# A change to a kernel

A Trainium2 kernel in Tile. Each change is traced through the code before it is run; then its result is given, and at the end why.

## The inputs

The reference program's inputs, by name, type and shape:

~~~text
x: float32 [8, 256, 512]
ctx_2048: float32 [8, 256, 512]
L0_xattn_Wq: float32 [512, 512]
L0_xattn_Wk: float32 [128, 512]
L0_xattn_Wv: float32 [128, 512]
L0_xattn_Wfc: float32 [512, 512]
L0_xattn_bfc: float32 [512]
L0_ffn_gate_weight: float32 [8, 512]
L0_ffn_gate_w: float32 [8, 352, 512]
L0_ffn_up_w: float32 [8, 352, 512]
L0_ffn_down_w: float32 [8, 512, 352]
L0_ffn_sh_gate_w: float32 [704, 512]
L0_ffn_sh_up_w: float32 [704, 512]
L0_ffn_sh_down_w: float32 [512, 704]
~~~

## The kernel

This version passes the check below.

~~~python
from contextlib import ExitStack
import concourse.bass as bass
import concourse.tile as tile
from concourse import mybir
from concourse.masks import make_identity
from concourse._compat import with_exitstack
F32 = mybir.dt.float32
I32 = mybir.dt.int32
ENG = mybir.EngineType
AF = mybir.ActivationFunctionType
ALU = mybir.AluOpType
AX = mybir.AxisListType
P = 128
B, S, D = 8, 256, 512
NT = B * S
NTT = NT // P
NC = D // P
QC = S // P
H, KVH, HD = 32, 8, 16
GH = H // KVH
NG = KVH // 4
KA = HD + 1
N_EXP, F = 8, 352
FS = 704
N_SH = FS // F
FCH = [(0, 128), (128, 128), (256, 96)]
TB = 512
NTB = NT // TB
TOP_K = 2
S_R = NT + P
N_TILE = TOP_K * NT // P - 1 + N_EXP
W = 528
W_ID = D + N_EXP
EPS = 1e-5
PSUM = bass.MemoryType.PSUM
PAUSE = 0.01, False
@with_exitstack
def xattn_ffn(
    ctx: ExitStack,
    tc: tile.TileContext,
    x: bass.AP,
    ctxT: bass.AP,
    wq: bass.AP,
    wkv: bass.AP,
    wfc: bass.AP,
    bfc: bass.AP,
    wgate: bass.AP,
    wsg: bass.AP,
    wsd: bass.AP,
    wgu: bass.AP,
    wd: bass.AP,
    out: bass.AP,
):
    nc = tc.nc
    ctx.enter_context(tc.manual_schedule(engines={ENG.PE, ENG.Activation, ENG.DVE, ENG.SP}))
    keep = ctx.enter_context(tc.tile_pool(name="keep", bufs=1))
    dram = ctx.enter_context(tc.tile_pool(name="dram", bufs=1, space=bass.MemoryType.DRAM))
    ps_m = ctx.enter_context(tc.tile_pool(name="ps_m", bufs=3, space=PSUM))
    right = ctx.enter_context(ExitStack())
    left = ctx.enter_context(ExitStack())
    ident = keep.tile([P, P], F32, name="ident")
    make_identity(nc, ident)
    t_exp = keep.tile([P, N_TILE], I32, name="t_exp")
    t_row = keep.tile([P, N_TILE], I32, name="t_row")
    t_one = keep.tile([P, N_TILE, N_EXP], F32, name="t_one")
    rows = dram.tile([N_EXP * S_R + P, W], F32, name="rows")
    feed = Shared(right, tc, ps_m, wsg, wsd, out)
    tail = attention(
        left, tc, ps_m, feed, x, ctxT, wq, wkv, wfc, bfc, wgate, out, ident,
        rows, t_exp, t_row, t_one,
    )
    left.close()
    routed(ctx, tc, ps_m, wgu, wd, ident, rows, t_exp, t_row, t_one, out, tail, right)
class Shared:
    TOTAL = (6 * 2 + 2 * 3) * 1.72
    def __init__(self, ph, tc, ps_m, wsg, wsd, out):
        self.nc, self.ps_m, self.wsg, self.wsd, self.out = tc.nc, ps_m, wsg, wsd, out
        wp = ph.enter_context(tc.tile_pool(name="wsh", bufs=1, side="right"))
        self.sums = ph.enter_context(tc.tile_pool(name="sums", bufs=2, side="right"))
        self.act = ph.enter_context(tc.tile_pool(name="act", bufs=1, side="right"))
        self.work = ph.enter_context(tc.tile_pool(name="sg", bufs=2, side="right"))
        self.gu = [
            [wp.tile([P, NC, F], F32, name=f"{n}{e}") for n in ("gate", "up")] for e in range(N_SH)
        ]
        self.down = [wp.tile([P, len(FCH), D], F32, name=f"wsd{e}") for e in range(N_SH)]
        self.hT, self.acc = {}, {}
    def load(self):
        nc = self.nc
        for e in range(N_SH):
            for k in range(2):
                nc.sync.dma_start(self.gu[e][k], self.wsg[e, :, k])
        for e in range(N_SH):
            nc.sync.dma_start(self.down[e], self.wsd[e])
    def pieces(self, b):
        nc, ps_m = self.nc, self.ps_m
        hT = self.hT.pop(b)
        act = self.act.tile([P, N_SH, len(FCH), S], F32, tag="act", name=f"act{b}")
        for e in range(N_SH):
            for fc, (f0, fn) in enumerate(FCH):
                ps = ps_m.tile([P, 2, S], F32, tag="m", name=f"gu{b}_{e}_{fc}")
                for i in range(2):
                    for c in range(NC):
                        nc.tensor.matmul(
                            ps[:fn, i],
                            lhsT=self.gu[e][i][:, c, f0 : f0 + fn],
                            rhs=hT[:, c],
                            start=(c == 0),
                            stop=(c == NC - 1),
                        )
                    if i == 0:
                        yield 1.72, True
                sg = self.work.tile([P, S], F32, tag="sg", name=f"sg{b}_{e}_{fc}")
                nc.scalar.activation(sg[:fn], ps[:fn, 0], AF.Tanh, scale=0.5)
                nc.vector.scalar_tensor_tensor(
                    sg[:fn], sg[:fn], 1.0, ps[:fn, 0], ALU.add, ALU.mult
                )
                nc.vector.scalar_tensor_tensor(
                    act[:fn, e, fc], sg[:fn], 0.5, ps[:fn, 1], ALU.mult, ALU.mult
                )
                yield 1.72, False
        acc = self.acc.pop(b)
        for q in range(QC):
            ps = ps_m.tile([P, D], F32, tag="m", name=f"o{b}_{q}")
            for e in range(N_SH):
                for fc, (_, fn) in enumerate(FCH):
                    nc.tensor.matmul(
                        ps,
                        lhsT=act[:fn, e, fc, q * P : (q + 1) * P],
                        rhs=self.down[e][:fn, fc],
                        start=(e == 0 and fc == 0),
                        stop=(e == N_SH - 1 and fc == len(FCH) - 1),
                    )
                    if (e, fc) in ((0, 1), (1, 0)):
                        yield 1.72, True
            nc.vector.tensor_add(acc[q], ps, acc[q])
            t0 = (b * QC + q) * P
            nc.sync.dma_start(self.out[t0 : t0 + P, :], acc[q])
            yield 1.72, False
class Filler:
    def __init__(self, *stages):
        self.stages = [[g, total, 0.0, ahead] for g, total, ahead in stages]
        self.credit = 0.0
        self.last, self.open = None, False
    def total(self):
        return sum(s[1] for s in self.stages)
    def step(self):
        s = self.last
        if not self.open:
            others = [t for t in self.stages if t is not self.last]
            s = min(others or self.stages, key=lambda t: t[2] / (t[1] * t[3]))
        piece = next(s[0], None)
        if piece is None:
            self.stages.remove(s)
            return
        cost, self.open = piece
        s[2] += cost
        self.credit -= cost
        self.last = s
    def fill(self, amount):
        self.credit += amount
        while self.stages and self.credit > 0:
            self.step()
    def drain(self):
        self.fill(1e9)
class Copies:
    def __init__(self, nc):
        self.by = {"ACT": nc.scalar.copy, "DVE": nc.vector.tensor_copy}
        self.free = "ACT"
    def __call__(self, dst, src):
        self.by[self.free](dst, src)
def routed(ctx, tc, ps_m, wgu, wd, ident, rows, t_exp, t_row, t_one, out, tail, right):
    nc = tc.nc
    weights = ctx.enter_context(tc.tile_pool(name="weights", bufs=1, reuse_waits="tile"))
    early = ctx.enter_context(tc.tile_pool(name="early", bufs=2, reuse_waits="tile"))
    ps_g = ctx.enter_context(tc.tile_pool(name="ps_g", bufs=2, space=PSUM, reuse_waits="tile"))
    ps_y = ctx.enter_context(tc.tile_pool(name="ps_y", bufs=1, space=PSUM, reuse_waits="tile"))
    wgu_all = weights.tile([P, N_EXP, NC, 2 * F], F32, name="wgu_all")
    wd_all = weights.tile([P, N_EXP, len(FCH), D], F32, name="wd_all")
    because = "worked out on the chip, at most N_EXP - 1 and N_EXP * S_R"
    def value(table, i, engine, top):
        return nc.values_load(
            table[0:1, i : i + 1],
            engines=(engine,),
            min_val=0,
            max_val=top,
            skip_runtime_bounds_check_because=because,
        )
    def up_weights(e):
        nc.sync.dma_start(wgu_all[:, e], wgu[e])
    def down_weights(e):
        nc.sync.dma_start(wd_all[:, e], wd[e])
    xs, xTs, acts, aTs, exps, w1s, ids = {}, {}, {}, {}, {}, {}, {}
    def load(i):
        first = value(t_row, i, ENG.SP, N_EXP * S_R)
        xs[i] = early.tile([P, W], F32, tag="xs", bufs=3, name=f"xs{i}")
        nc.sync.dma_start(xs[i], rows[bass.ds(first, P), :])
    def turn(i):
        row = xs.pop(i)
        ps = ps_m.tile([P, NC, P], F32, tag="m", name=f"rx{i}")
        for c in range(NC):
            nc.tensor.transpose(ps[:, c], row[:, c * P : (c + 1) * P], ident)
        xTs[i] = early.tile([P, NC, P], F32, tag="xT", name=f"rxT{i}")
        nc.scalar.copy(xTs[i], ps)
        wt = early.tile([P, N_EXP], F32, tag="wt", name=f"rw{i}")
        nc.vector.tensor_mul(wt, row[:, D : D + N_EXP], t_one[:, i])
        w1s[i] = early.tile([P, 1], F32, tag="w1", bufs=5, name=f"rw1_{i}")
        nc.vector.tensor_reduce(w1s[i], wt, AX.X, ALU.add)
        ids[i] = early.tile([P, 1], I32, tag="id", bufs=6, name=f"rid{i}")
        nc.vector.tensor_copy(ids[i], row[:, W_ID : W_ID + 1].bitcast(I32))
    def up(i):
        e = exps[i] = value(t_exp, i, ENG.PE, min(i, N_EXP - 1))
        seen = wgu_all[:, : min(i + 1, N_EXP)]
        gu = [ps_g.tile([P, F], F32, tag=f"g{k}", name=f"rg{i}_{k}") for k in range(2)]
        xT = xTs.pop(i)
        for k in range(2):
            for c in range(NC):
                w = seen[:, bass.ds(e, 1), c, k * F : (k + 1) * F]
                nc.tensor.matmul(
                    gu[k],
                    lhsT=xT[:, c],
                    rhs=w.rearrange("p o f -> p (o f)"),
                    start=(c == 0),
                    stop=(c == NC - 1),
                )
        sg = work.tile([P, F], F32, tag="sg", name=f"rsg{i}")
        nc.scalar.activation(sg, gu[0], AF.Silu)
        acts[i] = work.tile([P, F], F32, tag="act", name=f"ract{i}")
        nc.vector.tensor_mul(acts[i], gu[1], sg)
    def turn_act(i):
        a = acts.pop(i)
        ps = ps_m.tile([P, len(FCH), P], F32, tag="m", name=f"ra{i}")
        for fc, (f0, fn) in enumerate(FCH):
            nc.tensor.transpose(ps[:fn, fc], a[:, f0 : f0 + fn], ident)
        aT = aTs[i] = work.tile([P, len(FCH), P], F32, tag="aT", name=f"raT{i}")
        nc.vector.tensor_copy(aT[:, :2], ps[:, :2])
        nc.vector.tensor_copy(aT[: FCH[2][1], 2], ps[: FCH[2][1], 2])
    def down(i):
        e = exps.pop(i)
        seen = wd_all[:, : min(i + 1, N_EXP)]
        o = ps_y.tile([P, D], F32, tag="y", name=f"ro{i}")
        aT = aTs.pop(i)
        for fc, (_, fn) in enumerate(FCH):
            w = seen[:fn, bass.ds(e, 1), fc]
            nc.tensor.matmul(
                o,
                lhsT=aT[:fn, fc],
                rhs=w.rearrange("p o d -> p (o d)"),
                start=(fc == 0),
                stop=(fc == len(FCH) - 1),
            )
        y = work.tile([P, D], F32, tag="y", bufs=3, name=f"ry{i}")
        nc.vector.tensor_scalar(y, o, w1s.pop(i), None, ALU.mult)
        nc.gpsimd.indirect_dma_start(
            out=out,
            out_offset=bass.IndirectOffsetOnAxis(ap=ids.pop(i), axis=0),
            in_=y,
            in_offset=None,
            compute_op=ALU.add,
        )
    up_weights(0)
    up_weights(1)
    advance(tail, 3)
    load(0)
    load(1)
    down_weights(0)
    down_weights(1)
    up_weights(2)
    down_weights(2)
    advance(tail, 12)
    turn(0)
    for _ in tail:
        pass
    right.close()
    work = ctx.enter_context(
        tc.tile_pool(name="rwork", bufs=2, side="right", reuse_waits="tile")
    )
    for i in range(N_TILE + 2):
        if i + 2 < N_TILE:
            load(i + 2)
        if i + 3 < N_EXP:
            up_weights(i + 3)
            down_weights(i + 3)
        if i + 1 < N_TILE:
            turn(i + 1)
        if i < N_TILE:
            up(i)
        if 0 <= i - 2:
            down(i - 2)
        if 0 <= i - 1 < N_TILE:
            turn_act(i - 1)
def advance(stage, n):
    for _ in range(n):
        next(stage)
def attention(
    ph, tc, ps_m, feed, x, ctxT, wq, wkv, wfc, bfc, wgate, out, ident,
    rows, t_exp, t_row, t_one,
):
    nc = tc.nc
    cp = ph.enter_context(tc.tile_pool(name="aconst", bufs=1))
    p1 = ph.enter_context(tc.tile_pool(name="p1", bufs=1))
    p2 = ph.enter_context(tc.tile_pool(name="p2", bufs=2))
    p3 = ph.enter_context(tc.tile_pool(name="p3", bufs=3))
    small = ph.enter_context(tc.tile_pool(name="small", bufs=2))
    late = ph.enter_context(tc.tile_pool(name="late", bufs=1))
    ps_s = ph.enter_context(tc.tile_pool(name="ps_s", bufs=1, space=PSUM))
    ps_av = ph.enter_context(tc.tile_pool(name="ps_av", bufs=1, space=PSUM))
    nc.scalar.preload_act_table_set("exp_and_others")
    before = late.tile([P, P], F32, name="before")
    ones = late.tile([P, P], F32, name="ones")
    nc.gpsimd.memset(ones, 1.0)
    nc.gpsimd.affine_select(
        out=before,
        in_=ones,
        compare_op=ALU.is_gt,
        fill=0.0,
        base=0,
        pattern=[[1, P]],
        channel_multiplier=-1,
    )
    numbers = late.tile([P, N_EXP + NTT], I32, name="numbers")
    nc.gpsimd.iota(numbers[:, :N_EXP], pattern=[[S_R, N_EXP]], base=0, channel_multiplier=0)
    nc.gpsimd.iota(numbers[:, N_EXP:], pattern=[[P, NTT]], base=0, channel_multiplier=1)
    number_f = late.tile([P, 1], F32, name="number_f")
    nc.vector.tensor_copy(number_f, numbers[:, N_EXP : N_EXP + 1])
    first = late.tile([P, N_EXP], F32, name="first")
    nc.vector.tensor_copy(first, numbers[:, :N_EXP])
    count = late.tile([P, N_EXP], F32, name="count")
    nc.gpsimd.memset(count, 0.0)
    empty = late.tile([P, W], F32, name="empty")
    nc.gpsimd.memset(empty, 0.0)
    nc.gpsimd.iota(
        empty[:, W_ID : W_ID + 1].bitcast(I32), pattern=[[0, 1]], base=NT, channel_multiplier=1
    )
    mhalf = late.tile([P, QC], F32, name="mhalf")
    nc.gpsimd.memset(mhalf, -0.5)
    lower = late.tile([P, N_EXP, N_EXP], F32, name="lower")
    nc.gpsimd.memset(lower, 1.0)
    nc.gpsimd.affine_select(
        out=lower,
        in_=lower,
        compare_op=ALU.is_gt,
        fill=0.0,
        base=0,
        pattern=[[1, N_EXP], [-1, N_EXP]],
        channel_multiplier=0,
    )
    nm = [cp.tile([P, NG, GH, P], F32, name=f"nm{qc}") for qc in range(QC)]
    for t in nm:
        nc.gpsimd.memset(t, 0.0)
    vs = [cp.tile([P, QC, KVH, 32], F32, name=f"v{i}") for i in range(3)]
    for t in vs:
        nc.gpsimd.memset(t, 1.0)
    qtok = [cp.tile([P, NG * GH, 4, 32], F32, name=f"qtok{qc}") for qc in range(QC)]
    for t in qtok:
        nc.gpsimd.memset(t, 0.0)
    ktok = cp.tile([P, QC, KVH, 32], F32, name="ktok")
    nc.gpsimd.memset(ktok, 1.0)
    def load_tiles(pool, b, key):
        tiles = []
        for q in range(QC):
            t = pool.tile([P, D], F32, tag=f"{key}{q}", bufs=2, name=f"{key}{b}_{q}")
            nc.sync.dma_start(t, x[(b * QC + q) * P : (b * QC + q + 1) * P, :])
            tiles.append(t)
        return tiles
    def load_batch(b):
        xt = load_tiles(p2, b, "x")
        cT = p2.tile([P, NC, S], F32, tag="cT", name=f"cT{b}")
        nc.sync.dma_start(cT, ctxT[b])
        return xt, cT
    loaded = {0: load_batch(0)}
    wkv_sb = cp.tile([P, NC, 2 * KVH * HD], F32, name="wkv_sb")
    nc.sync.dma_start(wkv_sb, wkv)
    wq_sb = cp.tile([P, NC, D], F32, name="wq_sb")
    nc.sync.dma_start(wq_sb, wq)
    loaded[1] = load_batch(1)
    bfc_sb = cp.tile([P, D], F32, name="bfc_sb")
    nc.sync.dma_start(bfc_sb, bfc.partition_broadcast(P))
    wg_sb = cp.tile([P, NC, N_EXP], F32, name="wg_sb")
    nc.sync.dma_start(wg_sb, wgate)
    wfc_sb = cp.tile([P, NC, D], F32, name="wfc_sb")
    nc.sync.dma_start(wfc_sb, wfc)
    nc.sync.dma_start(out[NT:, :], empty[:, :D])
    nc.sync.dma_start(rows[N_EXP * S_R :, :], empty)
    def layernorm(tiles, b, key, width):
        mv = small.tile([P, QC, 2], F32, tag=f"mv{key}", name=f"mv{key}{b}")
        for q in range(QC):
            st = small.tile([P, 6], F32, tag="st", name=f"st{key}{b}_{q}")
            nc.vector.bn_stats(st, tiles[q])
            nc.vector.bn_aggr(mv[:, q], st)
        rstd = small.tile([P, QC], F32, tag=f"rstd{key}", name=f"rstd{key}{b}")
        nc.vector.tensor_scalar(rstd, mv[:, :, 1], EPS, None, ALU.add)
        nc.gpsimd.tensor_tensor(rstd, rstd, mhalf, ALU.pow)
        normed = []
        for q in range(QC):
            n = small.tile([P, width], F32, tag=f"row{key}", name=f"ln{key}{b}_{q}")
            nc.vector.tensor_scalar(
                n[:, :D], tiles[q], mv[:, q, 0:1], rstd[:, q : q + 1], ALU.subtract, ALU.mult
            )
            normed.append(n)
        return normed
    def transposed(row, dst, name):
        ps = ps_m.tile([P, NC, P], F32, tag="m", name=name)
        for c in range(NC):
            nc.tensor.transpose(ps[:, c], row[:, c * P : (c + 1) * P], ident)
        copy(dst, ps)
    copy = Copies(nc)
    qTs, kTs, os_ = {}, {}, {}
    def project(b):
        xt, cT = loaded.pop(b)
        normed = layernorm(xt, b, "a", D)
        v = vs[b % 3]
        ps = ps_m.tile([P, QC, 2, KVH, HD], F32, tag="m", name=f"pkv{b}")
        for kc in range(QC):
            for c in range(NC):
                nc.tensor.matmul(
                    ps[:, kc].rearrange("p o g d -> p (o g d)"),
                    lhsT=cT[:, c, kc * P : (kc + 1) * P],
                    rhs=wkv_sb[:, c],
                    start=(c == 0),
                    stop=(c == NC - 1),
                )
            if kc == 0:
                yield 1.72, True
        copy(ktok[:, :, :, 1:KA], ps[:, :, 0])
        copy(v[:, :, :, :HD], ps[:, :, 1])
        yield 1.72, False
        xT = p1.tile([P, NC, S], F32, tag="xT", name=f"xT{b}")
        for q in range(QC):
            transposed(normed[q], xT[:, :, q * P : (q + 1) * P], f"tx{b}_{q}")
            yield 0.44, False
        kT = p3.tile([P, NG, S], F32, tag="kT", name=f"kT{b}")
        kTs[b] = kT
        ps = ps_m.tile([P, NG, S], F32, tag="m", name=f"tk{b}")
        for G in range(NG):
            for kc in range(QC):
                nc.tensor.transpose(
                    ps[:, G, kc * P : (kc + 1) * P],
                    ktok[:, kc, 4 * G : 4 * G + 4].rearrange("p r d -> p (r d)"),
                    ident,
                )
        copy(kT, ps)
        yield 0.44, False
        for qc in range(QC):
            ps = ps_m.tile([P, NG * GH * 4, HD], F32, tag="m", name=f"pq{b}_{qc}")
            for c in range(NC):
                nc.tensor.matmul(
                    ps.rearrange("p h d -> p (h d)"),
                    lhsT=xT[:, c, qc * P : (qc + 1) * P],
                    rhs=wq_sb[:, c],
                    start=(c == 0),
                    stop=(c == NC - 1),
                )
                if c == 1:
                    yield 1.72, True
            to = qtok[qc].rearrange("p g r d -> p (g r) d")
            copy(to[:, :, 1:KA], ps)
            yield 1.72, False
        qT = p3.tile([P, NG, GH, S], F32, tag="qT", name=f"qT{b}")
        qTs[b] = qT
        for qc in range(QC):
            for G in range(NG):
                ps = ps_m.tile([P, GH, P], F32, tag="m", name=f"tq{b}_{qc}_{G}")
                for j in range(GH):
                    nc.tensor.transpose(
                        ps[:, j], qtok[qc][:, G * GH + j].rearrange("p r d -> p (r d)"), ident
                    )
                copy(qT[:, G, :, qc * P : (qc + 1) * P], ps)
                yield 0.44, False
    def maxima(b):
        qT, kT = qTs[b], kTs[b]
        def place(G, j0):
            ps = ps_m.tile([P, 2, S], F32, tag="m", name=f"tn{b}_{G}_{j0}")
            for j in range(2):
                for qc in range(QC):
                    nc.tensor.transpose(
                        ps[:, j, qc * P : (qc + 1) * P], nm[qc][:, G, j0 + j], ident
                    )
            nc.vector.tensor_add(qT[:, G, j0 : j0 + 2], ps, qT[:, G, j0 : j0 + 2])
        ready = []
        for G in range(NG):
            for j0 in range(0, GH, 2):
                for qc in range(QC):
                    ps = ps_s.tile([P, 4, 2, S], F32, tag="s", name=f"s1_{b}_{G}_{qc}_{j0}")
                    for j in range(2):
                        for r in range(4):
                            band = slice(32 * r, 32 * r + KA)
                            nc.tensor.matmul(
                                ps[:, r, j],
                                lhsT=qT[band, G, j0 + j, qc * P : (qc + 1) * P],
                                rhs=kT[band, G],
                                start=True,
                                stop=True,
                            )
                    to = nm[qc][:, G, j0 : j0 + 2].rearrange("p j (r x) -> p r j x", x=32)
                    nc.vector.tensor_reduce(to[:, :, :, 0], ps, AX.X, ALU.max, negate=True)
                    yield
                    if ready:
                        place(*ready.pop())
                    yield
                ready.append((G, j0))
        place(*ready.pop())
    def softmax(b):
        qT, kT, v = qTs.pop(b), kTs.pop(b), vs[b % 3]
        o = [p2.tile([P, D], F32, tag=f"o{qc}", bufs=1, name=f"o{b}_{qc}") for qc in range(QC)]
        os_[b] = o
        avs_ = {}
        def values(G, j0, kc, ex):
            if kc == 0:
                avs_[G, j0] = ps_av.tile([P, 2, S], F32, tag="av", name=f"av{b}_{G}_{j0}")
            av = avs_[G, j0]
            for r in range(4):
                nc.tensor.matmul(
                    av[32 * r : 32 * r + 32],
                    lhsT=v[:, kc, 4 * G + r],
                    rhs=ex[:, r],
                    start=(kc == 0),
                    stop=(kc == QC - 1),
                )
            if kc == QC - 1:
                sb = p2.tile([P, 2, S], F32, tag="avs", name=f"avs{b}_{G}_{j0}")
                nc.vector.tensor_copy(sb, av)
                return G, j0, sb
        def divide(G, j0, sb):
            ps = ps_m.tile([P, QC, 2, 4, 32], F32, tag="m", name=f"to{b}_{G}_{j0}")
            for qc in range(QC):
                for j in range(2):
                    nc.tensor.transpose(
                        ps[:, qc, j].rearrange("p r d -> p (r d)"),
                        sb[:, j, qc * P : (qc + 1) * P],
                        ident,
                    )
            rec = small.tile([P, QC, 2, 4, 1], F32, tag="rec", name=f"rec{b}_{G}_{j0}")
            nc.vector.reciprocal(rec, ps[:, :, :, :, HD : HD + 1])
            half = D // NG
            for qc in range(QC):
                to = o[qc][:, G * half : (G + 1) * half].rearrange(
                    "p (r j d) -> p j r d", r=4, j=GH
                )
                nc.vector.tensor_mul(
                    to[:, j0 : j0 + 2],
                    ps[:, qc, :, :, :HD],
                    rec[:, qc].to_broadcast([P, 2, 4, HD]),
                )
        behind, done = [], []
        for G in range(NG):
            for j0 in range(0, GH, 2):
                for kc in range(QC):
                    ps = ps_s.tile([P, 4, 2, S], F32, tag="s", name=f"s2_{b}_{G}_{kc}_{j0}")
                    for r in range(4):
                        band = slice(32 * r, 32 * r + KA)
                        nc.tensor.matmul(
                            ps[:, r],
                            lhsT=kT[band, G, kc * P : (kc + 1) * P],
                            rhs=qT[band, G, j0 : j0 + 2],
                            start=True,
                            stop=True,
                        )
                    ex = p2.tile([P, 4, 2, S], F32, tag="ex", name=f"ex{b}_{G}_{kc}_{j0}")
                    nc.scalar.activation(ex, ps, AF.Exp, scale=HD**-0.5)
                    yield
                    if done:
                        divide(*done.pop())
                    if behind:
                        done.append(values(*behind.pop()))
                        if done[-1] is None:
                            done.pop()
                    behind.append((G, j0, kc, ex))
                    yield
        last = values(*behind.pop())
        yield
        divide(*last)
    def close(b):
        acc = feed.acc[b] = load_tiles(feed.sums, b, "acc")
        for q in range(QC):
            nc.gpsimd.tensor_add(acc[q], acc[q], bfc_sb)
        o = os_.pop(b)
        for qc in range(QC):
            oT = p2.tile([P, NC, P], F32, tag="oT", bufs=1, name=f"oT{b}_{qc}")
            transposed(o[qc], oT, f"too{b}_{qc}")
            yield 0.44, False
            ps = ps_m.tile([P, D], F32, tag="m", name=f"fc{b}_{qc}")
            for c in range(NC):
                nc.tensor.matmul(
                    ps, lhsT=oT[:, c], rhs=wfc_sb[:, c], start=(c == 0), stop=(c == NC - 1)
                )
                if c == 1:
                    yield 1.72, True
            nc.vector.tensor_add(acc[qc], ps, acc[qc])
            yield 1.72, False
        n_rows = layernorm(acc, b, "f", W)
        hT = feed.hT[b] = feed.sums.tile([P, NC, S], F32, tag="hT", name=f"hT{b}")
        for qc, n in enumerate(n_rows):
            yield PAUSE
            yield PAUSE
            transposed(n, hT[:, :, qc * P : (qc + 1) * P], f"th{b}_{qc}")
        yield 0.9, False
        yield PAUSE
        yield from router(b, hT, n_rows)
    def ranks(s, n, name):
        shape = [P, QC, n, n]
        mine, other = s.unsqueeze(3).to_broadcast(shape), s.unsqueeze(2).to_broadcast(shape)
        gt = small.tile(shape, F32, tag=f"gt{n}", bufs=2, name=f"gt{name}")
        nc.vector.tensor_tensor(gt, other, mine, ALU.is_gt)
        eq = small.tile(shape, F32, tag=f"eq{n}", bufs=2, name=f"eq{name}")
        nc.vector.tensor_tensor(eq, other, mine, ALU.is_equal)
        nc.vector.tensor_mul(eq, eq, lower[:, :n, :n].unsqueeze(1).to_broadcast(shape))
        nc.vector.tensor_add(gt, gt, eq)
        rank = small.tile([P, QC, n], F32, tag=f"rank{n}", bufs=2, name=f"rank{name}")
        nc.vector.tensor_reduce(rank, gt, AX.X, ALU.add)
        return rank
    def router(b, hT, n_rows):
        ps = ps_m.tile([P, QC, N_EXP], F32, tag="m", name=f"lg{b}")
        for qc in range(QC):
            for c in range(NC):
                nc.tensor.matmul(
                    ps[:, qc],
                    lhsT=hT[:, c, qc * P : (qc + 1) * P],
                    rhs=wg_sb[:, c],
                    start=(c == 0),
                    stop=(c == NC - 1),
                )
        shape = [P, QC, N_EXP]
        top = small.tile([P, QC, 1], F32, tag="top", name=f"top{b}")
        nc.vector.tensor_reduce(top, ps, AX.X, ALU.max)
        s = small.tile(shape, F32, tag="score", name=f"score{b}")
        nc.vector.tensor_tensor(s, ps, top.to_broadcast(shape), ALU.subtract)
        nc.scalar.activation(s, s, AF.Exp)
        total = small.tile([P, QC, 1], F32, tag="total", name=f"total{b}")
        nc.vector.tensor_reduce(total, s, AX.X, ALU.add)
        nc.vector.reciprocal(total, total)
        nc.vector.tensor_mul(s, s, total.to_broadcast(shape))
        pairs = s.rearrange("p q (g e) -> p q g e", e=2)
        best = small.tile([P, QC, 4], F32, tag="best", name=f"best{b}")
        nc.vector.tensor_reduce(best, pairs, AX.X, ALU.max)
        gr = ranks(best, 4, f"g{b}")
        gm = small.tile([P, QC, 4], F32, tag="gm", name=f"gm{b}")
        nc.vector.tensor_scalar(gm, gr, 2.0, None, ALU.is_lt)
        nc.vector.tensor_mul(pairs, pairs, gm.unsqueeze(3).to_broadcast([P, QC, 4, 2]))
        er = ranks(s, N_EXP, f"e{b}")
        sel = small.tile(shape, F32, tag="sel", name=f"sel{b}")
        nc.vector.tensor_scalar(sel, er, float(TOP_K), None, ALU.is_lt)
        nc.vector.tensor_mul(s, s, sel)
        yield 1.0, False
        for _ in range(3):
            yield PAUSE
        pos = ps_m.tile([P, 2, QC, N_EXP], F32, tag="m", name=f"pos{b}")
        flat = sel.rearrange("p q e -> p (q e)")
        for k, m in enumerate((before, ones)):
            nc.tensor.matmul(
                pos[:, k].rearrange("p q e -> p (q e)"), lhsT=m, rhs=flat, start=True, stop=True
            )
        place = small.tile(shape, F32, tag="place", name=f"place{b}")
        for qc in range(QC):
            nc.vector.tensor_add(place[:, qc], count, first)
            nc.vector.tensor_add(place[:, qc], place[:, qc], pos[:, 0, qc])
            nc.vector.tensor_add(count, count, pos[:, 1, qc])
        for qc in range(QC):
            tt = b * QC + qc
            nc.vector.tensor_copy(n_rows[qc][:, D : D + N_EXP], s[:, qc])
            nc.gpsimd.tensor_copy(
                n_rows[qc][:, W_ID : W_ID + 1].bitcast(I32),
                numbers[:, N_EXP + tt : N_EXP + tt + 1],
            )
            nc.gpsimd.memset(n_rows[qc][:, W_ID + 1 :], 0.0)
        for k in range(TOP_K):
            mine = small.tile(shape, F32, tag="mine", name=f"mine{b}_{k}")
            nc.vector.scalar_tensor_tensor(mine, er, float(k), place, ALU.is_equal, ALU.mult)
            at = small.tile([P, QC, 1], F32, tag="at", name=f"at{b}_{k}")
            nc.vector.tensor_reduce(at, mine, AX.X, ALU.add)
            idx = small.tile([P, QC, 1], I32, tag="idx", bufs=4, name=f"idx{b}_{k}")
            nc.vector.tensor_copy(idx, at)
            for qc in range(QC):
                send(n_rows[qc], idx[:, qc])
    def send(row, idx):
        dma = nc.gpsimd.indirect_dma_start(
            out=rows,
            out_offset=bass.IndirectOffsetOnAxis(ap=idx, axis=0),
            in_=row,
            in_offset=None,
        ).ins
        tc.declare_no_dep(dma, group="rows", reason="no two of them write the same row")
        tc.add_to_no_dep_group("rows", dma)
    def plan():
        n16 = late.tile([P, NTT], F32, name="n16")
        nc.vector.tensor_copy(n16, numbers[:, N_EXP:])
        nc.vector.tensor_scalar(n16, n16, n16[:, 0:1], None, ALU.subtract)
        behind = late.tile([P, N_EXP], F32, name="behind")
        nc.vector.tensor_add(behind, count, first)
        nc.vector.tensor_scalar(behind, behind, number_f[:, 0:1], None, ALU.add)
        b_idx = late.tile([P, N_EXP, 1], I32, name="b_idx")
        nc.vector.tensor_copy(b_idx[:, :, 0], behind)
        for e in range(N_EXP):
            send(empty, b_idx[:, e])
        shape = [P, N_EXP, NTT]
        more = late.tile(shape, F32, name="more")
        nc.vector.tensor_tensor(
            more,
            count.unsqueeze(2).to_broadcast(shape),
            n16.unsqueeze(1).to_broadcast(shape),
            ALU.is_gt,
        )
        tiles = late.tile([P, N_EXP], F32, name="tiles")
        nc.vector.tensor_reduce(tiles, more, AX.X, ALU.add)
        nc.vector.tensor_scalar(tiles, tiles, 1.0, None, ALU.max)
        shape = [P, N_EXP, N_EXP]
        upto = late.tile(shape, F32, name="upto")
        nc.vector.tensor_mul(upto, lower, tiles.unsqueeze(1).to_broadcast(shape))
        start = late.tile([P, N_EXP], F32, name="start")
        nc.vector.tensor_reduce(start, upto, AX.X, ALU.add)
        end = late.tile([P, N_EXP], F32, name="end")
        nc.vector.tensor_add(end, start, tiles)
        nt_i = late.tile([P, N_TILE], I32, name="nt_i")
        nc.gpsimd.iota(nt_i, pattern=[[1, N_TILE]], base=0, channel_multiplier=0)
        n_t = late.tile([P, N_TILE], F32, name="n_t")
        nc.vector.tensor_copy(n_t, nt_i)
        shape = [P, N_TILE, N_EXP]
        mine = n_t.unsqueeze(2).to_broadcast(shape)
        here = late.tile(shape, F32, name="here")
        nc.vector.tensor_tensor(here, mine, end.unsqueeze(1).to_broadcast(shape), ALU.is_ge)
        e_t = late.tile([P, N_TILE], F32, name="e_t")
        nc.vector.tensor_reduce(e_t, here, AX.X, ALU.add)
        nc.vector.tensor_tensor(t_one, mine, start.unsqueeze(1).to_broadcast(shape), ALU.is_ge)
        nc.vector.tensor_sub(t_one, t_one, here)
        base = late.tile([P, N_EXP], F32, name="base")
        nc.vector.scalar_tensor_tensor(base, start, float(-P), first, ALU.mult, ALU.add)
        nc.vector.tensor_mul(here, t_one, base.unsqueeze(1).to_broadcast(shape))
        row = late.tile([P, N_TILE], F32, name="row")
        nc.vector.tensor_reduce(row, here, AX.X, ALU.add)
        nc.vector.scalar_tensor_tensor(row, n_t, float(P), row, ALU.mult, ALU.add)
        no = late.tile([P, N_TILE], F32, name="no")
        nc.vector.tensor_scalar(no, e_t, N_EXP - 0.5, None, ALU.is_gt)
        rest = late.tile([P, N_TILE], F32, name="rest")
        nc.vector.tensor_scalar(rest, row, -1.0, float(N_EXP * S_R), ALU.mult, ALU.add)
        nc.vector.tensor_mul(rest, rest, no)
        nc.vector.tensor_add(row, row, rest)
        nc.vector.tensor_copy(t_row, row)
        nc.vector.tensor_sub(e_t, e_t, no)
        nc.vector.tensor_copy(t_exp, e_t)
    PROJECT = 6 * 1.72 + 7 * 0.44
    CLOSE = 2 * (0.44 + 2 * 1.72) + 0.9 + 1.0 + 8 * PAUSE[0]
    for _ in project(0):
        pass
    loaded[2] = load_batch(2)
    other = Filler((project(1), PROJECT, 1.0))
    share = other.total() / 8
    for k, _ in enumerate(maxima(0)):
        if k % 2 == 0:
            other.fill(share)
    other.drain()
    feed.load()
    ends = None
    for b in range(B):
        if b + 3 < B:
            loaded[b + 3] = load_batch(b + 3)
        stages = []
        if b >= 2:
            stages.append((feed.pieces(b - 2), feed.TOTAL, 1.0))
        if b + 2 < B:
            stages.append((project(b + 2), PROJECT, 1.2))
        if b >= 1:
            stages.append((close(b - 1), CLOSE, 1.2))
        other = Filler(*stages)
        share = other.total() / 8
        scores, weights = maxima(b + 1) if b + 1 < B else None, softmax(b)
        for k in range(8):
            if scores:
                next(scores)
            if ends:
                next(ends, None)
                ends = None
            copy.free = "ACT"
            if scores:
                other.fill(0.6 * share)
            next(weights)
            next(weights)
            if scores:
                next(scores)
            copy.free = "DVE"
            other.fill(0.4 * share if scores else share)
        other.drain()
        if scores:
            next(scores, None)
        next(weights)
        ends = weights
    next(ends, None)
    copy.free = "ACT"
    last, rest = close(B - 1), feed.pieces(B - 2)
    more = False
    for _ in last:
        more = True
        while more:
            _, more = next(rest, (0, False))
    plan()
    for _ in rest:
        pass
    return feed.pieces(B - 1)
def kernel(**inputs):
    import numpy as np
    import concourse.bacc as bacc
    from concourse.bass_utils import run_bass_kernel_spmd
    a = {k: np.asarray(v) for k, v in inputs.items()}
    def chunked(w):
        return w.T.reshape(NC, P, -1).transpose(1, 0, 2)
    def up(w):
        return w.reshape(-1, F, D).transpose(0, 2, 1).reshape(-1, NC, P, F).transpose(0, 2, 1, 3)
    def down(w):
        t = np.zeros((w.shape[0], len(FCH) * P, D), w.dtype)
        t[:, :F] = w
        return t.reshape(-1, len(FCH), P, D).transpose(0, 2, 1, 3)
    arrays = {
        "x": a["x"].reshape(NT, D),
        "ctxT": a["ctx_2048"].transpose(0, 2, 1).reshape(B, NC, P, S).transpose(0, 2, 1, 3),
        "wq": chunked(a["L0_xattn_Wq"])
        .reshape(P, NC, NG, 4, GH, HD)
        .transpose(0, 1, 2, 4, 3, 5)
        .reshape(P, NC, D),
        "wkv": np.concatenate([chunked(a["L0_xattn_Wk"]), chunked(a["L0_xattn_Wv"])], axis=2),
        "wfc": chunked(a["L0_xattn_Wfc"]),
        "bfc": a["L0_xattn_bfc"],
        "wgate": chunked(a["L0_ffn_gate_weight"]),
        "wsg": np.stack([up(a["L0_ffn_sh_gate_w"]), up(a["L0_ffn_sh_up_w"])], axis=2),
        "wsd": down(a["L0_ffn_sh_down_w"].T.reshape(N_SH, F, D)),
        "wgu": np.concatenate([up(a["L0_ffn_gate_w"]), up(a["L0_ffn_up_w"])], axis=3),
        "wd": down(a["L0_ffn_down_w"].transpose(0, 2, 1)),
    }
    arrays = {k: np.ascontiguousarray(v) for k, v in arrays.items()}
    nc = bacc.Bacc("TRN2", target_bir_lowering=False, num_devices=1)
    args = [nc.dram_tensor(k, v.shape, F32, kind="ExternalInput").ap() for k, v in arrays.items()]
    args.append(nc.dram_tensor("y", (NT + P, D), F32, kind="ExternalOutput").ap())
    with tile.TileContext(nc) as tc:
        xattn_ffn(tc, *args)
    r = run_bass_kernel_spmd(nc, [arrays], core_ids=[0])
    return r.results[0]["y"][:NT].reshape(B, S, D)
~~~

## The check

Each version is built for the chip and then run in the instruction-level simulator with its race detector on. The run must end, and the outputs must be finite and agree with the reference within bounds. A version can fail by a data race, a semaphore race, a deadlock, NaN or inf, wrong values, a read of memory that it has not written, or a refusal by the build. The simulator fills memory that was never written with NaN and refuses most reads of bytes that still belong to an earlier tile. Tile gives a tile its slot at its first write; tiles of one tag take their slots in the order in which the code first writes them, while other ready work may be reordered; a deadlock over slots is found when the kernel is built.

## Change 1, to the kernel above

~~~diff
--- before.py
+++ after.py
@@ -355,15 +355,15 @@
         nc.gpsimd.memset(t, 0.0)
     ktok = cp.tile([P, QC, KVH, 32], F32, name="ktok")
     nc.gpsimd.memset(ktok, 1.0)
-    def load_tiles(pool, b, key):
+    def load_tiles(pool, b, key, bufs):
         tiles = []
         for q in range(QC):
-            t = pool.tile([P, D], F32, tag=f"{key}{q}", bufs=2, name=f"{key}{b}_{q}")
+            t = pool.tile([P, D], F32, tag=f"{key}{q}", bufs=bufs, name=f"{key}{b}_{q}")
             nc.sync.dma_start(t, x[(b * QC + q) * P : (b * QC + q + 1) * P, :])
             tiles.append(t)
         return tiles
     def load_batch(b):
-        xt = load_tiles(p2, b, "x")
+        xt = load_tiles(p2, b, "x", 1)
         cT = p2.tile([P, NC, S], F32, tag="cT", name=f"cT{b}")
         nc.sync.dma_start(cT, ctxT[b])
         return xt, cT
@@ -381,7 +381,7 @@
     nc.sync.dma_start(wfc_sb, wfc)
     nc.sync.dma_start(out[NT:, :], empty[:, :D])
     nc.sync.dma_start(rows[N_EXP * S_R :, :], empty)
-    def layernorm(tiles, b, key, width):
+    def layernorm(tiles, b, key, width, bufs):
         mv = small.tile([P, QC, 2], F32, tag=f"mv{key}", name=f"mv{key}{b}")
         for q in range(QC):
             st = small.tile([P, 6], F32, tag="st", name=f"st{key}{b}_{q}")
@@ -392,7 +392,7 @@
         nc.gpsimd.tensor_tensor(rstd, rstd, mhalf, ALU.pow)
         normed = []
         for q in range(QC):
-            n = small.tile([P, width], F32, tag=f"row{key}", name=f"ln{key}{b}_{q}")
+            n = small.tile([P, width], F32, tag=f"row{key}", bufs=bufs, name=f"ln{key}{b}_{q}")
             nc.vector.tensor_scalar(
                 n[:, :D], tiles[q], mv[:, q, 0:1], rstd[:, q : q + 1], ALU.subtract, ALU.mult
             )
@@ -404,10 +404,10 @@
             nc.tensor.transpose(ps[:, c], row[:, c * P : (c + 1) * P], ident)
         copy(dst, ps)
     copy = Copies(nc)
-    qTs, kTs, os_ = {}, {}, {}
+    qTs, kTs, os_, to_route = {}, {}, {}, {}
     def project(b):
         xt, cT = loaded.pop(b)
-        normed = layernorm(xt, b, "a", D)
+        normed = layernorm(xt, b, "a", D, 2)
         v = vs[b % 3]
         ps = ps_m.tile([P, QC, 2, KVH, HD], F32, tag="m", name=f"pkv{b}")
         for kc in range(QC):
@@ -501,7 +501,7 @@
         place(*ready.pop())
     def softmax(b):
         qT, kT, v = qTs.pop(b), kTs.pop(b), vs[b % 3]
-        o = [p2.tile([P, D], F32, tag=f"o{qc}", bufs=1, name=f"o{b}_{qc}") for qc in range(QC)]
+        o = [p2.tile([P, D], F32, tag=f"o{qc}", name=f"o{b}_{qc}") for qc in range(QC)]
         os_[b] = o
         avs_ = {}
         def values(G, j0, kc, ex):
@@ -570,7 +570,7 @@
         yield
         divide(*last)
     def close(b):
-        acc = feed.acc[b] = load_tiles(feed.sums, b, "acc")
+        acc = feed.acc[b] = load_tiles(feed.sums, b, "acc", 2)
         for q in range(QC):
             nc.gpsimd.tensor_add(acc[q], acc[q], bfc_sb)
         o = os_.pop(b)
@@ -587,15 +587,14 @@
                     yield 1.72, True
             nc.vector.tensor_add(acc[qc], ps, acc[qc])
             yield 1.72, False
-        n_rows = layernorm(acc, b, "f", W)
+        n_rows = layernorm(acc, b, "f", W, 4)
         hT = feed.hT[b] = feed.sums.tile([P, NC, S], F32, tag="hT", name=f"hT{b}")
         for qc, n in enumerate(n_rows):
             yield PAUSE
             yield PAUSE
             transposed(n, hT[:, :, qc * P : (qc + 1) * P], f"th{b}_{qc}")
+        to_route[b] = hT, n_rows
         yield 0.9, False
-        yield PAUSE
-        yield from router(b, hT, n_rows)
     def ranks(s, n, name):
         shape = [P, QC, n, n]
         mine, other = s.unsqueeze(3).to_broadcast(shape), s.unsqueeze(2).to_broadcast(shape)
@@ -608,7 +607,8 @@
         rank = small.tile([P, QC, n], F32, tag=f"rank{n}", bufs=2, name=f"rank{name}")
         nc.vector.tensor_reduce(rank, gt, AX.X, ALU.add)
         return rank
-    def router(b, hT, n_rows):
+    def router(b):
+        hT, n_rows = to_route.pop(b)
         ps = ps_m.tile([P, QC, N_EXP], F32, tag="m", name=f"lg{b}")
         for qc in range(QC):
             for c in range(NC):
@@ -640,7 +640,7 @@
         sel = small.tile(shape, F32, tag="sel", name=f"sel{b}")
         nc.vector.tensor_scalar(sel, er, float(TOP_K), None, ALU.is_lt)
         nc.vector.tensor_mul(s, s, sel)
-        yield 1.0, False
+        yield 0.9, False
         for _ in range(3):
             yield PAUSE
         pos = ps_m.tile([P, 2, QC, N_EXP], F32, tag="m", name=f"pos{b}")
@@ -671,6 +671,7 @@
             nc.vector.tensor_copy(idx, at)
             for qc in range(QC):
                 send(n_rows[qc], idx[:, qc])
+        yield 0.9, False
     def send(row, idx):
         dma = nc.gpsimd.indirect_dma_start(
             out=rows,
@@ -737,7 +738,8 @@
         nc.vector.tensor_sub(e_t, e_t, no)
         nc.vector.tensor_copy(t_exp, e_t)
     PROJECT = 6 * 1.72 + 7 * 0.44
-    CLOSE = 2 * (0.44 + 2 * 1.72) + 0.9 + 1.0 + 8 * PAUSE[0]
+    CLOSE = 2 * (0.44 + 2 * 1.72) + 0.9 + 4 * PAUSE[0]
+    ROUTER = 2 * 0.9 + 3 * PAUSE[0]
     for _ in project(0):
         pass
     loaded[2] = load_batch(2)
@@ -755,6 +757,7 @@
         stages = []
         if b >= 2:
             stages.append((feed.pieces(b - 2), feed.TOTAL, 1.0))
+            stages.append((router(b - 2), ROUTER, 2.0))
         if b + 2 < B:
             stages.append((project(b + 2), PROJECT, 1.2))
         if b >= 1:
@@ -784,15 +787,16 @@
         ends = weights
     next(ends, None)
     copy.free = "ACT"
-    last, rest = close(B - 1), feed.pieces(B - 2)
-    more = False
-    for _ in last:
-        more = True
-        while more:
-            _, more = next(rest, (0, False))
+    before_last = router(B - 2)
+    other = Filler((before_last, ROUTER, 3.0), (feed.pieces(B - 2), feed.TOTAL, 1.0))
+    for _ in close(B - 1):
+        other.fill(1.72)
+    for _ in before_last:
+        pass
+    for _ in router(B - 1):
+        other.fill(1.72)
     plan()
-    for _ in rest:
-        pass
+    other.drain()
     return feed.pieces(B - 1)
 def kernel(**inputs):
     import numpy as np
~~~

### Trace

1. The hunks in order.
- `load_tiles` takes `bufs`; tags `x0`, `x1` in `p2` go from 2 slots to 1.
- `layernorm` takes `bufs`; tag `rowa` stays at 2, tag `rowf` (`[P, W]`) goes to 4.
- New dict `to_route`.
- Tags `o0`, `o1` go from 1 slot to the pool's 2.
- Tags `acc0`, `acc1` stay at 2.
- `close` no longer runs the router; it stores `hT, n_rows` in `to_route[b]`.
- `router(b)` pops them and gains a final yield; `CLOSE` changes and `ROUTER` is added.
- `router(b - 2)` becomes a stage of iteration b. It touches `hT`, `rowf`, PSUM tag `m`, `count`, `rows`.
- The tail is reordered around a `Filler` holding `before_last` and `feed.pieces(B - 2)`.

2. One slot for `x`: which queue entries sit behind the batch 1 load? `ENG.SP` is in `manual_schedule`, taken here to mean issue in code order. The SP order is: x0_0, x0_1, cT0, `wkv_sb`, `wq_sb`, x1_0, x1_1, cT1, `bfc_sb`, `wg_sb`, `wfc_sb`, the two `empty` stores, then batch 2.
x1_0 needs the slot of x0_0. The readers of x0_0 are `bn_stats` and `nc.vector.tensor_scalar(n[:, :D], tiles[q], ...)` in `project(0)`. They need the x0 DMAs, `mhalf`, the GpSimd `pow` and two free `rowa` slots. None of these lies behind x1_0 on SP, so the slot frees.

3. Batch 2 and the loop. `loaded[2] = load_batch(2)` is written before `project(1)`. x2_q waits for the layernorm of `project(1)` on DVE. That layernorm is emitted at the first fill inside `maxima(0)`. The DVE work ahead of it depends on cT0, `wkv_sb` and `wq_sb`, all ahead of x2 on SP. Behind x2 come cT2 and `feed.load()`, first needed in iterations 0 and 2.
In iteration b, `load_batch(b + 3)` waits for the layernorm of `project(b + 2)`, emitted in the same iteration. Behind it on SP sit the `acc` loads of `close(b - 1)` and the `out` stores of `pieces(b - 2)`. The base already has this shape: cT has 2 slots, so cT(b+3) waits on `project(b + 1)`, one iteration earlier. The new wait is tighter.

4. Can DVE meet an instruction that needs the `acc` load before that layernorm? The stage order decides. All progress values start at 0 and `min` takes the first of equals among stages other than `last`.
- b=0: only `project(2)`.
- b=1: stages `project(3)`, `close(0)`. The first step is `project(3)`, whose layernorm comes before its first yield.
- b=2..5: the steps are `pieces` (open, so two steps), then `router`, then `project`, then `close`. With `router` last, `project` and `close` both stand at 0, and `project` is first in the list.
So the layernorm always precedes `close`'s `tensor_add(acc[qc], ps, acc[qc])` on DVE. The `pow` of that layernorm is written before `nc.gpsimd.tensor_add(acc[q], acc[q], bfc_sb)`, which waits on the `acc` load; GpSimd is not in `manual_schedule`, so that wait need not hold back the `pow`.
DVE work ahead of the layernorm is the `maxima` reduce, the pending `divide`, the first `pieces` group, the router's first part and possibly softmax steps. `pieces` needs the shared weights from `feed.load()`, which lie after x2 and ahead of x3. The router needs `wg_sb`. The pending `divide` writes `o(b-1)`, which now has a second slot. No cycle forms. At b=4, x7 is the last load, consumed by `project(7)` at b=5.

5. `acc` loads: acc(b-1) takes the slot of acc(b-3), whose `out` store was issued in iteration b-1, ahead on SP. Closed by `other.drain()` at the end of each iteration.

6. `hT`, 2 slots. hT(b-1) is written in iteration b into the slot of hT(b-3). Its readers, `pieces(b-3)` and now `router(b-3)`, both ran in iteration b-1 and were drained. In the tail, hT7 replaces hT5, read in iteration 7. `feed.hT.pop` and `to_route.pop` are separate dicts; `router(b - 2)` pops lazily at its first step, after `close(b - 2)` drained.

7. `rowf`, 4 slots, two tiles per batch. Batch b-1 is written in iteration b while batch b-2 awaits its `send`: four live. Batch b-1 takes the slots of batch b-3, sent in iteration b-1. In the tail, batch 7 replaces batch 5, and batch 6 is still live: four. Columns 0..511 come from the layernorm, 512..519 from `s`, 520 from `numbers`, 521..527 from the `memset`, all before `send`.

8. PSUM tag `m`, 3 slots. Does the router hold a slot across a yield? `lg` is read by `tensor_reduce(top, ...)` and `tensor_tensor(s, ps, ...)` before the first yield. `pos` is read by the `place` loop before the last yield. An open piece holds one slot and `step` returns to `self.last`. In the tail, `close(7)` yields `1.72, True` at `c == 1` with `fc7_qc` open while `other.fill(1.72)` runs. One fill uses one step at 1.72, or router 0.9 with or without a step, or one pause and a `pieces` step; credit is spent by the first 1.72 step. At most two or three new tiles could appear, so the count needs checking.
Tail fills: fill 1 runs router part one (credit 0.82), then gu(0,0) opens (-0.9). Fill 2, with `fc7_0` open, finishes gu(0,0): no new tile, credit -0.9. Fill 3: pause, then gu(0,1) opens. Fill 4 finishes it. Fill 5, with `fc7_1` open: pause, gu(0,2) opens, one new tile. `fc7_1` then completes, while gu(0,2) stays open to fill 6. The open gu tile sees at most one other tile between fills: `too7_1` after fill 3, for example. Later `th7_0`, `th7_1` and `lg7` each come singly, with a fill between. Fills 7/8, 9/10 pair as open/close: fill 7 opens gu(1,0), fill 8 closes it, fill 9 runs `pos6` and opens gu(1,1), fill 10 closes it, fill 11 opens gu(1,2). `lg7` follows, then fill 12 closes it. Never more than three are needed.

9. Exhausted generator: `before_last` run to its end outside the `Filler` makes `next(s[0], None)` return None, and the stage is removed. `others or self.stages` covers a single stage. During `router(7)`, fills 13..15 run the down group of q=0, three steps, closed before `pos7`. Fill 16 opens o6_1; `plan()` uses no PSUM.

10. `count` order: routers run 0..5 in the loop, then 6 fully, then 7, then `plan()`. `score` and `sel` have 2 slots and one router is live at a time. The last router `send` precedes `plan()` because the loop exhausts `router(B - 1)`.

11. Space per partition: `x` -2×2048 = -4096, `o` +4096, `rowf` +2×2112 = +4224 bytes. Net +4224 bytes; the trade of `x` against `o` cancels. The base headroom is not formed here, so the fit stays the open risk.

12. No certain fault appeared. The riskiest new access is the single-slot `x` load heading the SP queue; it is closed by `project(b + 2)` standing before `close(b - 1)` in `stages`, with `normed = layernorm(xt, b, "a", D, 2)` ahead of its first yield. The remaining risks are a refusal for the extra 4224 bytes, then a slot cycle. The forecast is a pass.

Verdict before the run: it passes the check (chance of passing: 77 in 100).

### Result

The version passed the check. It also gave the right result on a Trainium2 chip.

## Why change 1 passed

A near version deadlocked:

~~~text
DeadlockException: Deadlock detected!
Tile o2_1_1250 (needed by I-1435, InstTensorTensor from kernel.py::539) is waiting for a slot of tag 'o1' of pool 'p2' (bufs=1); all of that tag's slots are held by o1_1_824.
Tile too1_1_1500 (needed by I-1501, InstMatmult from kernel.py::404) is waiting for a slot of tag 'm' of pool 'ps_m' (bufs=3); all of that tag's slots are held by gu0_1_0_1415, pos0_1449, to2_0_0_1427.
If the tiles on a line above must be live at the same time, raise bufs= for their tag or give some of them another tag.
  line 834, in kernel: with tile.TileContext(nc) as tc:
~~~

From that version to this one:

~~~diff
--- before.py
+++ after.py
@@ -356,13 +356,13 @@
     ktok = cp.tile([P, QC, KVH, 32], F32, name="ktok")
     nc.gpsimd.memset(ktok, 1.0)
-    def load_tiles(pool, b, key):
+    def load_tiles(pool, b, key, bufs):
         tiles = []
         for q in range(QC):
-            t = pool.tile([P, D], F32, tag=f"{key}{q}", bufs=2, name=f"{key}{b}_{q}")
+            t = pool.tile([P, D], F32, tag=f"{key}{q}", bufs=bufs, name=f"{key}{b}_{q}")
             nc.sync.dma_start(t, x[(b * QC + q) * P : (b * QC + q + 1) * P, :])
             tiles.append(t)
         return tiles
     def load_batch(b):
-        xt = load_tiles(p2, b, "x")
+        xt = load_tiles(p2, b, "x", 1)
         cT = p2.tile([P, NC, S], F32, tag="cT", name=f"cT{b}")
         nc.sync.dma_start(cT, ctxT[b])
@@ -502,5 +502,5 @@
     def softmax(b):
         qT, kT, v = qTs.pop(b), kTs.pop(b), vs[b % 3]
-        o = [p2.tile([P, D], F32, tag=f"o{qc}", bufs=1, name=f"o{b}_{qc}") for qc in range(QC)]
+        o = [p2.tile([P, D], F32, tag=f"o{qc}", name=f"o{b}_{qc}") for qc in range(QC)]
         os_[b] = o
         avs_ = {}
@@ -571,5 +571,5 @@
         divide(*last)
     def close(b):
-        acc = feed.acc[b] = load_tiles(feed.sums, b, "acc")
+        acc = feed.acc[b] = load_tiles(feed.sums, b, "acc", 2)
         for q in range(QC):
             nc.gpsimd.tensor_add(acc[q], acc[q], bfc_sb)
~~~

The weakest place is the first `divide` of `softmax(b)`. It writes `o[qc]` of batch b while `close(b - 1)` may not yet have read batch b-1's `o` in `transposed(o[qc], oT, ...)`.

The near version kept `bufs=1` on `tag=f"o{qc}"`. Its message shows the cycle. `o2_1` (I-1435) waits for the slot of `o1_1`, whose reader `too1_1` (I-1501) waits for an `m` slot. All three are held. `to2_0_0` is the input of the stuck `tensor_mul`. `gu0_1_0` and `pos0` likely stay held because their VectorE readers are written behind it.

The rule comes from the message: tiles of one tag that must be live together need that many slots. This version drops `bufs=1`, so `o` takes the two slots of `p2`. `o2_1` then takes the slot of batch 0, read in `close(0)` before the previous `other.drain()`.

The starting kernel passed with `bufs=1`, likely because `Filler` wrote `too1_1` before that `divide` (not run). The change lowers `CLOSE` from 9.74 to 8.70. The key at which `step` picks that transpose, 3.88 / (`CLOSE` × 1.2), rises from 0.33 to 0.37, so it comes later.

The trace in hindsight. The forecast was right, but it missed the deciding line. Step 4 checked `o` only for the pending `divide`, and step 8 counted `m` slot by slot only in the tail.

Step 8, "fill 9 runs `pos6` and opens gu(1,1)", is false: credit 0.79 − 0.9 = −0.11 ends fill 9. Fill 10 opens gu(1,1), 11 closes it, and 12 opens gu(1,2) after `lg7`.

Step 9, "closed before `pos7`. Fill 16 opens o6_1", is false: o6_0 opens at fill 14, stays open across `pos7` and closes at 16.

Step 2 guessed what `manual_schedule` does. The build settles step 11's 4224 bytes and step 12's slot cycle.

To carry over. When a change re-times interleaved generator stages in Tile, take each tag with one slot and check that the old tile's last reader is written before the new tile's first write. If it is not, count the PSUM slots that reader needs against those whose readers queue behind the waiting write.
